# A change to a kernel

A Trainium2 kernel in raw Bass. Each change is traced through the code before it is run; then its result is given, and at the end why.

## The inputs

From the reference program:

~~~python
kernel_name = 'mk_vit_tower_d1_tok_img768_r4_075182'
~~~

The reference program's inputs, by name, type and shape:

~~~text
x: float32 [16, 3, 112, 112]
L0_tok_W_lin: float32 [192, 768]
L0_tok_b_lin: float32 [192]
L0_attn_Wqkv: float32 [576, 192]
L0_attn_Wp: float32 [192, 192]
L0_attn_bp: float32 [192]
L0_attn_w_q: float32 [12, 16]
L0_attn_w_k: float32 [12, 16]
L0_ffn_w_router: float32 [192, 8]
L0_ffn_wi: float32 [8, 192, 768]
L0_ffn_wo: float32 [8, 768, 192]
~~~

## The kernel

This version passes the check below. Parts that the changes do not touch are left out, as marked.

~~~python
from contextlib import ExitStack
import numpy as np
import concourse.bass as bass
from concourse import mybir
F32 = mybir.dt.float32
F32R = mybir.dt.float32r
BF16 = mybir.dt.bfloat16
ALU = mybir.AluOpType
ACT = mybir.ActivationFunctionType
AX = mybir.AxisListType
IMAGES, N_TOK, D = 16, 49, 192
PATCH = 768
KT = PATCH // 128
HEADS, HD = 12, 16
SCALE = float(HD) ** -0.5
EPS = 1e-5
E, F, CAP = 8, 768, 30
G, S = 8, 98
GH = G // 2
TH = GH * S
DA, DB = 128, 64
FT = F // 128
HS = GH * CAP
SLOTS = G * CAP
EC = E * CAP
NB = 12
B_COLS = 4 * N_TOK
A_COLS = 2 * B_COLS
QKV_J = DA + DB + DB + DB
QKV_W = 3 * QKV_J
SMALL = {}
def _place(name, width, at=[0]):
    SMALL[name] = (at[0], width)
    at[0] += width
_place("bias", D)
_place("ident", 128)
_place("eps", 2)
_place("power", 2)
# ... lines 39 to 41 left out
SMALL_FIRST = SMALL["wqk"][0] + SMALL["wqk"][1]
# ... lines 43 to 48 left out
_place("ones", S)
_place("rank", GH * E)
_place("iota", CAP)
SMALL_W = sum(w for _, w in SMALL.values())
WO = F
WEXP = WO + FT * D
def build(nc, x_in, wtok_in, wqkv_in, small_in, wexp_in, wexp_b_in, out):
    ctx = ExitStack()
    with ctx:
        def sb(name, shape, dt=F32, scope=ctx):
            return scope.enter_context(nc.sbuf_tensor(name, shape, dt))
        def sem(name):
            return ctx.enter_context(nc.semaphore(name))
        ps = ctx.enter_context(nc.psum_tensor("ps", [128, 8, 512], F32))
        small = sb("small", [128, SMALL_W])
        def const(name, rows=128):
            at, w = SMALL[name]
            return small[0:rows, at:at + w]
        filler = sb("filler", [128, 512], BF16)
        tri = sb("tri", [S, S], BF16)
        ones = sb("ones", [S, S], BF16)
        blk = sb("blk", [128, 4, 128])
        h = sb("h", [S, G, D])
        xn = sb("xn", [S, G, D])
        stats = sb("stats", [S, G, 6])
        moments = sb("moments", [S, G, 2])
        var = sb("var", [S, G])
        rstd = sb("rstd", [S, G])
        minus_mean = sb("minus_mean", [S, G])
        ln_bias = sb("ln_bias", [S, G])
        ACT_NORMS = (3, 4, 5)
        xn2t_a = sb("xn2t_a", [128, G, S])
        xn2t_b = sb("xn2t_b", [DB, G, S])
        x_lo = sb("x_lo", [S, G, D + DB], F32R)
        shifted = sb("shifted", [S, G, E])
        ex = sb("ex", [S, G, E])
        ex2 = sb("ex2", [S, G, E])
        ranked = sb("ranked", [S, G, E])
        ranked2 = sb("ranked2", [S, G, E])
        chosen = sb("chosen", [S, 2, 2, GH * E], BF16)
        slot2 = sb("slot2", [S, 2, 2, GH * E])
        slot = sb("slot", [S, 2, GH * E])
        gate = sb("gate", [S, 2, 3, GH * E])
        cols = sb("cols", [S, 2, 6, GH])
        disp = sb("disp", [S, G, EC], F32R)
        comb = sb("comb", [S, G, EC])
        comb7 = sb("comb7", [S, G, HS])
        ei = [sb(f"ei_{p}", [128, 2, E, SLOTS], F32R) for p in ("hi", "lo")]
        raw = sb("raw", [128, 2, WEXP])
        raw_b = sb("raw_b", [DB, 2, F])
        w = [sb(f"wexp{i}", [128, 2, WEXP], F32R) for i in range(2)]
        w_b = [sb(f"wexp_b{i}", [128, F], F32R) for i in range(2)]
        early = ExitStack()
        wqkv_hi = sb("wqkv_hi", [128, 2, QKV_W], F32R, early)
        wqkv_lo = sb("wqkv_lo", [128, 2, QKV_W], F32R, early)
        xnt_a = [sb(f"xnt_a_{p}", [128, G * S], F32R, early) for p in ("hi", "lo")]
        xnt_b = sb("xnt_b", [128, G * S], F32R, early)
        acol = sb("acol", [128, 2, 2, 5, NB], F32, early)
        def attention_tensors(half, names):
            return {n: sb(f"{n}{half}", [128, NB, N_TOK], F32, early) for n in names}
        att = [attention_tensors(0, "q"), attention_tensors(1, "")]
        unsplit = ExitStack()
        wqkv = sb("wqkv", [128, 2, QKV_W], F32, unsplit)
        unsplit.close()
        att[0].update(attention_tensors(0, "kvew"))
        embedding = ExitStack()
        x = sb("x", [128, 4, KT, 2 * S], F32, embedding)
        wtok = sb("wtok", [128, KT, D], F32, embedding)
        embedding.close()
        att[1].update(attention_tensors(1, "qkvew"))
        x_hi = sb("x_hi", [S, G, D + DB], F32R, early)
        early.close()
        h_hi = [sb(f"h_hi{i}", [128, FT, SLOTS], F32R) for i in range(2)]
        h_lo = [sb(f"h_lo{i}", [128, FT, SLOTS], F32R) for i in range(2)]
        y = sb("y", [HS, 2, 2, D])
        y_all = sb("y_all", [HS, 2, G, D])
        res = sb("res", [S, G, D])
        combT = sb("combT", [HS, G, 2, S])
        comb7T = sb("comb7T", [HS, G, S])
        y_low = sb("y_low", [HS, 2, D])
        x_loaded = [sem(f"x_loaded{c}") for c in range(5)]
        wtok_loaded = [sem(f"wtok_loaded{c}") for c in range(2)]
        filler_ready = sem("filler_ready")
        small_loaded = sem("small_loaded")
        wqkv_loaded = sem("wqkv_loaded")
        tables_loaded = sem("tables_loaded")
        qkv_hi = sem("qkv_hi")
        qkv_lo = sem("qkv_lo")
        biased = sem("biased")
        cast_ready = sem("cast_ready")
        blk_ready = sem("blk_ready")
        tok_ready = sem("tok_ready")
        added = sem("added")
# ... lines 142 to 166 left out
        tr2_ready = sem("tr2_ready")
        xn2t_ready = sem("xn2t_ready")
        router_ready = sem("router_ready")
        x_hi_ready = sem("x_hi_ready")
# ... lines 171 to 181 left out
        gate_step = sem("gate_step")
        comb_ready = sem("comb_ready")
        ei_hi_psum = sem("ei_hi_psum")
        ei_lo_psum = sem("ei_lo_psum")
        ei_hi_ready = sem("ei_hi_ready")
        ei_lo_ready = [sem(f"ei_lo_ready{i}") for i in range(2)]
        combT_psum = sem("combT_psum")
        combT_ready = sem("combT_ready")
        comb7_zero = sem("comb7_zero")
        comb7_ready = sem("comb7_ready")
        comb7T_psum = sem("comb7T_psum")
        comb7T_ready = sem("comb7T_ready")
        y_low_held = sem("y_low_held")
        wi_loaded = [sem(f"wi_loaded{i}") for i in range(2)]
        wo_loaded = [sem(f"wo_loaded{i}") for i in range(2)]
        wi_hi = sem("wi_hi")
        wi_lo = sem("wi_lo")
        wi_b_lo = sem("wi_b_lo")
        wo_hi = sem("wo_hi")
        wo_lo = sem("wo_lo")
        hid_psum = sem("hid_psum")
        hid_hi = sem("hid_hi")
        hid_lo = sem("hid_lo")
        y_psum = sem("y_psum")
        y_held = sem("y_held")
        y_moved = [sem(f"y_moved{i}") for i in range(2)]
        mix_psum = sem("mix_psum")
        res_ready = sem("res_ready")
        stored = sem("stored")
        block = ctx.enter_context(nc.Block())
        def blocks(bank):
            quads = ps[:, bank:bank + 2, :].rearrange("p b (h c) -> p (b h) c", h=2)[:, 0:NB // 4, 0:B_COLS]
            return quads.rearrange("p b (s n) -> p b s n", n=N_TOK)
        def a_blocks(bank):
            return ps[:, bank, :].rearrange("p (h c) -> p h c", h=2)[:, :, 0:B_COLS]
        def quads(t):
            return t.rearrange("p (b s) n -> p b s n", b=NB // 4)
        def spread(col):
            return col.rearrange("p (b s) -> p b s", b=NB // 4).unsqueeze(3).broadcast_to([128, NB // 4, 4, N_TOK])
        def normed(g, norm):
            p = norm * GH + g // 2
            by_act = [n in ACT_NORMS for n in range(p + 1)]
            return (xn_by_act, xn_by_dve)[not by_act[p]], 2 * (by_act.count(by_act[p]) - 1) + g % 2 + 1
        EMBED_BANK = 0
        TURN_BANK = 2
        PROJ_BANK = {"q": (4, 0), "k": (6, 6), "v": (4, 0)}
        LOGIT_BANK = ((2, 2), (6, 6))
        OUT_BANK = (4, 0)
        DISP_BANK = (4, 6, 2)
        Y_BANK = (6, 0)
        MIX_BANK = 2
        COMBT_BANK = (2, 6)
        COMB7T_BANK = 4
        def y_banks(e):
            bank = Y_BANK[e == E - 1]
            return ps[0:HS, bank:bank + 2, :]
        def dispatched(g, part):
            return ps[:, DISP_BANK[g % 3] + part, 0:2 * EC].rearrange("p (k e c) -> p k e c", k=2, e=E)
        def slots_of(t, g):
            return t[:, :, :, g * CAP:g * CAP + CAP]
        @block.sync
        def _(sp):
            half_k = KT // 2
            wtok_v = wtok_in.rearrange("p (k d) -> p k d", k=KT)
            x_v = x_in.rearrange("c p (k t) -> c p k t", k=KT)
            for k in (0, half_k):
                sp.dma_start(wtok[:, k:k + half_k, :], wtok_v[:, k:k + half_k, :]).then_inc(wtok_loaded[k // half_k], 16)
                sp.dma_start(x[:, 0, k:k + half_k], x_v[0, :, k:k + half_k]).then_inc(x_loaded[k // half_k], 16)
            sp.dma_start(small[:, 0:SMALL_FIRST], small_in[:, 0:SMALL_FIRST]).then_inc(small_loaded, 16)
            sp.dma_start(x[:, 1], x_v[1]).then_inc(x_loaded[2], 16)
            sp.dma_start(wqkv[:].rearrange("p k d -> p (k d)"), wqkv_in).then_inc(wqkv_loaded, 16)
            sp.dma_start(small[:, SMALL_FIRST:], small_in[:, SMALL_FIRST:]).then_inc(tables_loaded, 16)
            sp.dma_start(x[:, 2], x_v[2]).then_inc(x_loaded[3], 16)
            sp.dma_start(x[:, 3], x_v[3]).then_inc(x_loaded[4], 16)
            def load_in(e):
                sp.dma_start(raw[:, e % 2, 0:WO], wexp_in[e, :, 0:WO]).then_inc(wi_loaded[e % 2], 16)
                sp.dma_start(raw_b[:, e % 2, :], wexp_b_in[e]).then_inc(wi_loaded[e % 2], 16)
            def load_out(e):
                sp.dma_start(raw[:, e % 2, WO:WEXP], wexp_in[e, :, WO:WEXP]).then_inc(wo_loaded[e % 2], 16)
            def move_y(e):
                sp.wait_ge(y_held, e + 1)
                dst = y_all[CAP * (e % 4):CAP * (e % 4) + CAP, e // 4].rearrange("c (h g) d -> c h g d", h=2)
                for g in range(GH):
                    sp.dma_start(dst[:, :, g, :], y[g * CAP:g * CAP + CAP, e % 2]).then_inc(y_moved[e % 2], 16)
            for e in range(2):
                load_in(e)
                load_out(e)
            for e in range(2, E):
                sp.wait_ge(wi_hi, e - 1)
                sp.wait_ge(wi_lo, e - 1)
                sp.wait_ge(wi_b_lo, e - 1)
                load_in(e)
                sp.wait_ge(wo_hi, e - 1)
                sp.wait_ge(wo_lo, e - 1)
                load_out(e)
                if e >= 3:
                    move_y(e - 3)
            for e in range(E - 3, E - 1):
# ... lines 280 to 286 left out
        def _(pe):
            def mm(o, a, b, first, last):
                return nc.tensor.matmul(o, a, b, start=first, stop=last)
            def mm3(o, a, b, first, last):
                mm(o, a[0], b[0], first, False)
                mm(o, a[0], b[1], False, False)
                return mm(o, a[1], b[0], False, last)
            def embed(g):
                if g > 0 and g % 2 == 0:
                    pe.wait_ge(x_loaded[g // 2 + 1], 16)
                if g >= 2:
                    pe.wait_ge(added, g - 1)
                for k in range(KT):
                    if g == 0 and k % (KT // 2) == 0:
                        pe.wait_ge(wtok_loaded[k // (KT // 2)], 16)
                        pe.wait_ge(x_loaded[k // (KT // 2)], 16)
                    last = mm(ps[0:S, EMBED_BANK + g % 2, 0:D], x[:, g // 2, k, (g % 2) * S:(g % 2) * S + S],
                              wtok[:, k, :], k == 0, k == KT - 1)
                last.then_inc(tok_ready, 1)
            def transposed(g, done):
                b = TURN_BANK + g % 2
                nc.tensor.transpose(ps[0:DA, b, 0:S], xn[:, g, 0:DA], const("ident", S)[:, 0:S])
                nc.tensor.transpose(ps[0:DB, b, 128:128 + S], xn[:, g, DA:D], const("ident", S)[:, 0:S]).then_inc(done, 1)
            def turn(g):
                pe.wait_ge(*normed(g, 0))
                if g in (4, 5):
                    pe.wait_ge(att_shift[0], 1)
                elif g >= 2:
                    pe.wait_ge(xnt_lo_ready, g - 1)
                transposed(g, tr_ready)
            def project(j, half):
# ... lines 318 to 326 left out
                if half == 0:
                    pe.wait_ge(qkv_lo, 1 if j == "q" else 3)
                w0 = QKV_J * n
                t0 = TH * half
                def product(o, at, tokens, first, last):
                    hi, lo = (t[:, :, w0 + at:w0 + at + 128] for t in (wqkv_hi, wqkv_lo))
                    x_a, x_b = [t[:, tokens] for t in xnt_a], xnt_b[:, tokens]
                    mm3(o, (hi[:, 0, :], lo[:, 0, :]), x_a, first, False)
                    mm(o, hi[:, 1, :], x_b, False, False)
                    return mm(o, lo[:, 1, :], x_b, False, last)
                product(a_blocks(bank), 0, slice(t0, t0 + A_COLS), True, True)
                o = ps[:, bank + 1, 0:B_COLS]
                product(o, DA + DB, slice(t0, t0 + B_COLS), True, False)
                product(o, DA, slice(t0 + B_COLS, t0 + A_COLS), False, True).then_inc(proj_ready[j], 1)
            def logits(stage, half):
                bank = LOGIT_BANK[stage][half]
                if stage == 0:
# ... lines 344 to 346 left out
                    src = att[half]["q"]
                else:
                    pe.wait_ge(proj_held["k"], half + 1)
                    pe.wait_ge(kq_ready, half + 1)
# ... lines 351 to 353 left out
                mm(ps[:, bank + 1, 0:B_COLS], blk[:, 2 * stage + 1, :], src[:, A_COLS:], True,
                   True).then_inc(att_logits[stage], 1)
            def fill(n, bank=7):
                for _ in range(n):
                    mm(ps[:, bank, :], filler[:, 0:128], filler[:], True, True)
            def acc(o, a, b, first, last):
                return nc.tensor.matmul(o, a, b, start=first, stop=last, skip_group_check=True)
            def out_operands(t, g):
                t = t[:].rearrange("p s n -> p (s n)")
                r, c = DB * (g // 2), A_COLS + g % 2 * S
                return t[:, g * S:g * S + S], t[r:r + DB, c:c + S], r
            def residual_q(half):
                bank = OUT_BANK[half]
                pe.wait_ge(proj_held["v"], half + 1)
                for g in range(GH):
                    q_a, q_b, r = out_operands(att[half]["q"], g)
                    o = ps[0:S, bank + g // 2, g % 2 * D:g % 2 * D + D]
                    acc(o[:, 0:DA], q_a, const("ident"), g % 2 == 0, False)
                    acc(o[:, DA:D], q_b, const("ident")[r:r + DB, r:r + DB], False, False)
            def attention_out(half):
                bank = OUT_BANK[half]
                pe.wait_ge(u_ready, half + 1)
                for g in range(GH):
                    o = ps[0:S, bank + g // 2, g % 2 * D:g % 2 * D + D]
                    u_a, u_b, r = out_operands(att[half]["w"], g)
                    acc(o, u_a, const("wp_a"), False, False)
                    last = acc(o, u_b, const("wp_b")[r:r + DB, :], False, g % 2 == 1)
                    if g % 2 == 1:
                        last.then_inc(attn_out, 1)
            def turn2(g):
                pe.wait_ge(*normed(g, 1))
                if g < 2:
                    pe.wait_ge(att_shift[0], 2)
                else:
                    pe.wait_ge(xn2t_ready, g - 1)
                transposed(g, tr2_ready)
            def router(p):
                for gg in (2 * p, 2 * p + 1):
                    pe.wait_ge(xn2t_ready, gg + 1)
                    at = gg % GH * E
                    o = ps[0:S, OUT_BANK[p // 2], at:at + E]
                    mm(o, xn2t_a[:, gg, :], const("router_a"), True, False)
                    last = mm(o, xn2t_b[:, gg, :], const("router_b", DB), False, True)
                last.then_inc(router_ready, 1)
            def cumulate(half):
                bank = OUT_BANK[half] + 1
                pe.wait_ge(first_ready, half + 1)
                mm(ps[0:S, bank, 0:GH * E], tri[:], chosen[:, half, 0, :], True, True)
                mm(ps[0:S, bank, GH * E:2 * GH * E], ones[:], chosen[:, half, 0, :], True, False)
                pe.wait_ge(choice_ready, half + 1)
                mm(ps[0:S, bank, GH * E:2 * GH * E], tri[:], chosen[:, half, 1, :], False, True).then_inc(cum_ready, 1)
            def dispatch(g):
                pe.wait_ge(x_lo_ready, g // 2 + 1)
                pe.wait_ge(disp_ready, g // 2 + 1)
                if g == 0:
                    pe.wait_ge(cum_used, 1)
                elif g == 2:
                    pe.wait_ge(xn2t_ready, G)
                elif g >= 3:
                    pe.wait_ge(ei_hi_ready, g - 2)
                    pe.wait_ge(ei_lo_ready[(g - 3) // GH], (g - 3) % GH + 1)
                for i, (part, done) in enumerate(((x_hi, ei_hi_psum), (x_lo, ei_lo_psum))):
                    for c in range(2):
                        last = mm(ps[:, DISP_BANK[g % 3] + i, c * EC:c * EC + EC], part[:, g, c * 128:c * 128 + 128],
                                  disp[:, g, :], True, True)
                    last.then_inc(done, 1)
            def turn_comb(half):
                pe.wait_ge(comb_ready, half + 1)
                if half == 0:
                    pe.wait_ge(xn2t_ready, G)
                else:
                    pe.wait_ge(cum_used, 2)
                for q in range(4):
                    g = GH * half + q
                    b = COMBT_BANK[half] + q // 2
                    for s in range(2):
                        c = (q % 2 * 2 + s) * 128
                        rows = (HS, HS - CAP)[s]
                        last = nc.tensor.transpose(ps[0:rows, b, c:c + S], comb[:, g, s * HS:s * HS + rows],
                                                   const("ident", S)[:, 0:S])
                last.then_inc(combT_psum, 1)
            def turn_comb7():
                pe.wait_ge(comb7_ready, 2)
                for g in range(G):
                    last = nc.tensor.transpose(ps[0:HS, COMB7T_BANK + g // GH, g % GH * 128:g % GH * 128 + S],
                                               comb7[:, g, :], const("ident", S)[:, 0:S])
                last.then_inc(comb7T_psum, 1)
            def expert_in(e, pairs=range(FT // 2)):
                pe.wait_ge(wi_hi, e + 1)
                pe.wait_ge(wi_lo, e + 1)
                pe.wait_ge(wi_b_lo, e + 1)
                buf = e % 2
                for pair in pairs:
                    for t in range(2):
                        f = 2 * pair + t
                        o = ps[:, 3 * buf + pair, t * SLOTS:t * SLOTS + SLOTS]
                        mm3(o, [w[buf][:, p, f * 128:f * 128 + 128] for p in range(2)], [p[:, 0, e, :] for p in ei], True, False)
                        mm(o, w_b[buf][:, f * 128:f * 128 + 128], ei[0][:, 1, e, :], False, False)
                        last = mm(o, w_b[buf][:, f * 128:f * 128 + 128], ei[1][:, 1, e, :], False, True)
                    last.then_inc(hid_psum, 1)
            def expert_out(e, buf):
                pe.wait_ge(wo_hi, e + 1)
                pe.wait_ge(wo_lo, e + 1)
                pe.wait_ge(hid_hi, 3 * (e + 1))
                pe.wait_ge(hid_lo, 3 * (e + 1))
                for half in range(2):
                    bank = ps[0:HS, Y_BANK[e == E - 1] + half, 0:2 * D]
                    for f in range(FT):
                        cols = slice(half * HS, half * HS + HS)
                        wo = w[buf][:, :, WO + f * D:WO + f * D + D]
                        acc(bank.rearrange("p (h d) -> p h d", h=2), h_hi[buf][:, f, cols], wo, f == 0, False)
                        last = acc(bank[:, 0:D], h_lo[buf][:, f, cols], wo[:, 0, :], False, f == FT - 1)
                last.then_inc(y_psum, 1)
            def mixed(g):
                return ps[0:S, MIX_BANK + g // 2, g % 2 * 256:g % 2 * 256 + D]
            pe.wait_ge(filler_ready, 1)
            fill(11)
            embed(0)
            embed(1)
            embed(2)
            embed(3)
            pe.wait_ge(small_loaded, 16)
            turn(0)
            turn(1)
            embed(4)
            turn(2)
            turn(3)
            embed(5)
            project("q", 0)
            project("k", 0)
            logits(0, 0)
            embed(6)
# ... lines 486 to 492 left out
            residual_q(0)
            project("q", 1)
            project("k", 1)
            logits(0, 1)
            project("v", 1)
            pe.wait_ge(tables_loaded, 16)
            attention_out(0)
            residual_q(1)
            logits(1, 1)
            pe.wait_ge(att_shift[1], 2)
            fill(3)
            pe.wait_ge(att_exp[1], 2)
            fill(5)
            turn2(0)
            turn2(1)
            fill(2)
            attention_out(1)
            turn2(2)
            turn2(3)
            router(0)
            router(1)
            fill(4)
            turn2(4)
            turn2(5)
            fill(1)
            router(2)
            fill(2)
            turn2(6)
            turn2(7)
            fill(1)
            router(3)
            pe.wait_ge(cast_ready, 2)
            cumulate(0)
            fill(3, 7)
            dispatch(0)
            pe.wait_ge(route_shift, 2)
            fill(1, 0)
            dispatch(1)
            fill(4, 0)
            cumulate(1)
            fill(2, 0)
            dispatch(2)
            fill(1, 0)
            dispatch(3)
            dispatch(4)
            dispatch(5)
            fill(1, 0)
            dispatch(6)
            fill(1, 0)
            dispatch(7)
            pe.wait_ge(ei_hi_ready, G)
            pe.wait_ge(ei_lo_ready[0], GH)
            pe.wait_ge(ei_lo_ready[1], GH)
            turn_comb(0)
            expert_in(0, (0,))
            turn_comb7()
            expert_in(0, (1,))
            turn_comb(1)
            pe.wait_ge(combT_ready, 1)
            expert_in(0, (2,))
            for e in range(E - 1):
                if e == 0:
                    pe.wait_ge(comb7T_ready, 1)
                else:
                    pe.wait_ge(hid_lo, 3 * e)
                expert_in(e + 1)
                if e == 0:
                    pe.wait_ge(combT_ready, 2)
                else:
                    pe.wait_ge(y_held, e)
                expert_out(e, e % 2)
            pe.wait_ge(hid_lo, 3 * E)
            pe.wait_ge(y_moved[0], 16 * GH * 2)
            pe.wait_ge(y_moved[1], 16 * GH * 2)
            for g in range(G):
                acc(mixed(g), combT[:, g, 0, :], y_all[:, 0, g, :], g % 2 == 0, False)
            expert_out(E - 1, (E - 1) % 2)
            pe.wait_ge(y_moved[0], 16 * GH * 4)
            pe.wait_ge(y_moved[1], 16 * GH * 3)
            n = HS - CAP
            for g in range(G):
                acc(mixed(g), combT[0:n, g, 1, :], y_all[0:n, 1, g, :], False, False)
            pe.wait_ge(y_held, E)
            for g in range(G):
                last = acc(mixed(g), comb7T[:, g, :], y[:, (E - 1) % 2, g // GH, :], False, g % 2 == 1)
                if g % 2 == 1:
                    last.then_inc(mix_psum, 1)
        @block.scalar
        def _(act):
            def copy_turned(g, ready, to_a, to_b, bank, done, count):
                act.wait_ge(ready, count)
                nc.scalar.activation(to_a, ps[0:DA, bank, 0:S], ACT.Copy)
                nc.scalar.activation(to_b, ps[0:DB, bank, 128:128 + S], ACT.Copy).then_inc(done, 1)
            def hold(j, half):
                bank = PROJ_BANK[j][half]
                act.wait_ge(proj_ready[j], half + 1)
                nc.scalar.activation(quads(att[half][j][:]), blocks(bank), ACT.Copy).then_inc(proj_held[j], 1)
            def att_exps(stage, half):
                act.wait_ge(att_shift[stage], half + 1)
                e = att[half]["e"]
                nc.scalar.activation(e[:], e[:], ACT.Exp).then_inc(att_exp[stage], 1)
            def turned1(g):
                bank, cols = TURN_BANK + g % 2, slice(g * S, g * S + S)
                act.wait_ge(tr_ready, g + 1)
                nc.scalar.activation(xnt_a[0][:, cols], ps[0:DA, bank, 0:S], ACT.Copy)
                nc.scalar.activation(xnt_b[0:DB, cols], ps[0:DB, bank, 128:128 + S], ACT.Copy).then_inc(xnt_hi_ready, 1)
            def split_qkv(j):
                cols = slice(QKV_J * j, QKV_J * j + QKV_J)
                nc.scalar.activation(wqkv_hi[:, :, cols], wqkv[:, :, cols], ACT.Copy).then_inc(qkv_hi, 1)
            def turned2(g):
                copy_turned(g, tr2_ready, xn2t_a[:, g, :], xn2t_b[:, g, :], TURN_BANK + g % 2, xn2t_ready, g + 1)
            def norm_apply(p):
                act.wait_ge(ln_bias_ready, p - ACT_NORMS[0] + 1)
                for i in range(2):
                    g = 2 * (p % GH) + i
                    nc.scalar.activation(xn[:, g, :], h[:, g, :], ACT.Identity, bias=ln_bias[:, g:g + 1],
                                         scale=rstd[:, g:g + 1]).then_inc(xn_by_act, 1)
            def split_x(p):
                act.wait_ge(*normed(2 * p + 1, 1))
                gs = slice(2 * p, 2 * p + 2)
                nc.scalar.activation(x_hi[:, gs, 0:D], xn[:, gs, :], ACT.Copy)
                nc.scalar.activation(x_hi[:, gs, D:], xn[:, gs, DA:], ACT.Copy).then_inc(x_hi_ready, 1)
            def route_exps(half):
                act.wait_ge(route_shift, half + 1)
                gs = slice(GH * half, GH * half + GH)
                nc.scalar.activation(ex[:, gs, :], shifted[:, gs, :], ACT.Exp).then_inc(route_exp, 1)
            def slots_hi(g):
                act.wait_ge(ei_hi_psum, g + 1)
                nc.scalar.activation(slots_of(ei[0], g), dispatched(g, 0), ACT.Copy).then_inc(ei_hi_ready, 1)
            def slots_lo(g):
                act.wait_ge(ei_lo_psum, g + 1)
                nc.scalar.activation(slots_of(ei[1], g), dispatched(g, 1), ACT.Copy).then_inc(ei_lo_ready[0], 1)
            def split_in(e):
                act.wait_ge(wi_loaded[e % 2], 2 * 16 * (e // 2 + 1))
                if e >= 2:
                    act.wait_ge(hid_psum, 3 * (e - 1))
                nc.scalar.activation(w_b[e % 2][0:DB, :], raw_b[:, e % 2, :], ACT.Copy)
                nc.scalar.activation(w[e % 2][:, 0, 0:WO], raw[:, e % 2, 0:WO], ACT.Copy).then_inc(wi_hi, 1)
            def split_out(e):
                act.wait_ge(wo_loaded[e % 2], 16 * (e // 2 + 1))
                if e >= 2:
                    act.wait_ge(y_psum, e - 1)
                nc.scalar.activation(w[e % 2][:, 0, WO:WEXP], raw[:, e % 2, WO:WEXP], ACT.Copy).then_inc(wo_hi, 1)
            def hidden_hi(e, pairs=range(FT // 2)):
                for pair in pairs:
                    act.wait_ge(hid_psum, 3 * e + pair + 1)
                    if e >= 2 and pair == 0:
                        act.wait_ge(y_psum, e - 1)
                    nc.scalar.activation(h_hi[e % 2][:, 2 * pair:2 * pair + 2, :],
                                         ps[:, 3 * (e % 2) + pair, 0:2 * SLOTS].rearrange("p (t s) -> p t s", t=2),
                                         ACT.Relu).then_inc(hid_hi, 1)
            def turned_comb(half):
                act.wait_ge(combT_psum, half + 1)
                for s in range(2):
                    rows = (HS, HS - CAP)[s]
                    src = ps[0:rows, COMBT_BANK[half]:COMBT_BANK[half] + 2, :]
                    src = src.rearrange("p b (g e s) -> p b g e s", g=2, e=2)[:, :, :, s, 0:S]
                    dst = combT[0:rows, GH * half:GH * half + GH, s, :].rearrange("p (b g) s -> p b g s", b=2)
                    last = nc.scalar.activation(dst, src, ACT.Copy)
                last.then_inc(combT_ready, 1)
            def turned_comb7():
                act.wait_ge(comb7T_psum, 1)
                src = ps[0:HS, COMB7T_BANK:COMB7T_BANK + 2, :].rearrange("p b (g s) -> p b g s", g=GH)[:, :, :, 0:S]
                nc.scalar.activation(comb7T[:].rearrange("p (b g) s -> p b g s", b=2), src, ACT.Copy)\
                    .then_inc(comb7T_ready, 1)
            def low_y(e):
                act.wait_ge(y_psum, e + 1)
                if e >= 1:
                    act.wait_ge(y_held, e)
                nc.scalar.activation(y_low[:], y_banks(e)[:, :, D:2 * D], ACT.Copy).then_inc(y_low_held, 1)
# ... lines 663 to 720 left out
        def _(dve):
            def norm_stats(p):
                g0 = 2 * (p % GH)
                for i in range(2):
                    (embedded, attended)[p // GH](g0 + i)
                for i in range(2):
                    dve.wait_ge(added, 2 * p + i + 1)
                    nc.vector.bn_stats(stats[:, g0 + i, :], h[:, g0 + i, :]).then_inc(ln_stats, 1)
                for i in range(2):
                    dve.wait_ge(ln_stats, 2 * p + i + 1)
                    nc.vector.bn_aggr(moments[:, g0 + i, :], stats[:, g0 + i, :]).then_inc(ln_moments, 1)
            def norm_apply(p):
                dve.wait_ge(ln_rstd, p + 1)
                for i in range(2):
                    g = 2 * (p % GH) + i
                    nc.vector.tensor_scalar(xn[:, g, :], h[:, g, :], moments[:, g, 0:1], rstd[:, g:g + 1],
                                            ALU.subtract, ALU.mult).then_inc(xn_by_dve, 1)
            def turned1(g):
                bank, cols = TURN_BANK + g % 2, slice(g * S, g * S + S)
                dve.wait_ge(xnt_hi_ready, g + 1)
                nc.vector.tensor_tensor(xnt_a[1][:, cols], ps[0:DA, bank, 0:S], xnt_a[0][:, cols].bitcast(F32), ALU.subtract)
                nc.vector.tensor_tensor(xnt_b[DB:128, cols], ps[0:DB, bank, 128:128 + S], xnt_b[0:DB, cols].bitcast(F32),
                                        ALU.subtract).then_inc(xnt_lo_ready, 1)
            def embedded(g):
                dve.wait_ge(tok_ready, g + 1)
                nc.vector.tensor_tensor(h[:, g, :], ps[0:S, EMBED_BANK + g % 2, 0:D], const("bias", S), ALU.add).then_inc(added, 1)
            def attended(g):
                dve.wait_ge(attn_out, g // 2 + 1)
                dve.wait_ge(biased, g // 2 + 1)
                bank = OUT_BANK[g // GH] + g % GH // 2
                nc.vector.tensor_tensor(h[:, g, :], ps[0:S, bank, g % 2 * D:g % 2 * D + D], h[:, g, :],
                                        ALU.add).then_inc(added, 1)
            def col(half, stage, n):
                return acol[:, half, stage, n, :]
            def softmax_shift(stage, half):
                lg, e = blocks(LOGIT_BANK[stage][half]), att[half]["e"]
                dve.wait_ge(att_logits[stage], half + 1)
                nc.vector.tensor_reduce(col(half, stage, 0).rearrange("p (b s) -> p b s", b=NB // 4), lg, AX.X,
                                        ALU.max).then_inc(att_max[stage], 1)
                dve.wait_ge(att_max[stage], half + 1)
                if stage == 1:
                    dve.wait_ge(att_weighted[0], half + 1)
                nc.vector.tensor_tensor(quads(e[:]), lg, spread(col(half, stage, 0)), ALU.subtract)\
                    .then_inc(att_shift[stage], 1)
            def softmax_sum(stage, half):
                dve.wait_ge(att_exp[stage], half + 1)
                nc.vector.tensor_reduce(col(half, stage, 1), att[half]["e"][:], AX.X, ALU.add).then_inc(att_sum[stage], 1)
                dve.wait_ge(att_sum[stage], half + 1)
                nc.vector.reciprocal(col(half, stage, 3), col(half, stage, 1)).then_inc(att_rsum[stage], 1)
            def softmax_mean(stage, half):
                dve.wait_ge(att_weighted[stage], half + 1)
                nc.vector.tensor_reduce(col(half, stage, 2), att[half]["w"][:], AX.X, ALU.add).then_inc(att_wsum[stage], 1)
                dve.wait_ge(att_wsum[stage], half + 1)
                dve.wait_ge(att_rsum[stage], half + 1)
                nc.vector.tensor_tensor(col(half, stage, 4), col(half, stage, 2), col(half, stage, 3), ALU.mult)\
                    .then_inc(att_glob[stage], 1)
                dve.wait_ge(att_glob[stage], half + 1)
                src, done = (("k", kq_ready), ("v", u_ready))[stage]
                dve.wait_ge(proj_held[src], half + 1)
                nc.vector.tensor_tensor(quads(att[half]["w"][:]), quads(att[half][src][:]),
                                        spread(col(half, stage, 4)), ALU.mult).then_inc(done, 1)
            steps = [0]
            def step(ins):
                steps[0] += 1
                ins.then_inc(route_step, 1)
                dve.wait_ge(route_step, steps[0])
            def per_group(c):
                return c.unsqueeze(2).broadcast_to([S, GH, E])
            def route_shifts(half):
                gs = slice(GH * half, GH * half + GH)
                lg = ps[0:S, OUT_BANK[half], 0:GH * E].rearrange("p (g e) -> p g e", g=GH)
                dve.wait_ge(router_ready, 2 * (half + 1))
                step(nc.vector.tensor_reduce(cols[:, half, 0, :], lg, AX.X, ALU.max))
                nc.vector.tensor_tensor(shifted[:, gs, :], lg, per_group(cols[:, half, 0, :]), ALU.subtract)\
                    .then_inc(route_shift, 1)
            def flat(t):
                return t.rearrange("p g e -> p (g e)")
            def route_first(half):
                gs = slice(GH * half, GH * half + GH)
                rank = const("rank", S)
                rank3 = rank.rearrange("p (g e) -> p g e", g=GH)
                first = chosen[:, half, 0, :].rearrange("p (g e) -> p g e", g=GH)
                dve.wait_ge(route_exp, half + 1)
                step(nc.vector.scalar_tensor_tensor(flat(ranked[:, gs, :]), flat(ex[:, gs, :]), 1.0, rank, ALU.is_ge, ALU.mult))
                step(nc.vector.tensor_reduce(cols[:, half, 3, :], ranked[:, gs, :], AX.X, ALU.max))
                nc.vector.tensor_tensor(first, rank3, per_group(cols[:, half, 3, :]), ALU.is_equal).then_inc(first_ready, 1)
                nc.vector.tensor_reduce(cols[:, half, 1, :], ex[:, gs, :], AX.X, ALU.add)
            def route_second(half):
                gs = slice(GH * half, GH * half + GH)
                rank3 = const("rank", S).rearrange("p (g e) -> p g e", g=GH)
                second = chosen[:, half, 1, :].rearrange("p (g e) -> p g e", g=GH)
                dve.wait_ge(first_ready, half + 1)
                step(nc.vector.scalar_tensor_tensor(flat(ex2[:, gs, :]), chosen[:, half, 0, :], -2.0, flat(ex[:, gs, :]),
                                                    ALU.mult, ALU.add))
                step(nc.vector.tensor_reduce(cols[:, half, 4, :], ex2[:, gs, :], AX.X, ALU.max))
                step(nc.vector.tensor_tensor(ranked2[:, gs, :], ex2[:, gs, :], per_group(cols[:, half, 4, :]), ALU.is_equal))
                step(nc.vector.tensor_tensor(ranked[:, gs, :], ranked2[:, gs, :], rank3, ALU.mult))
                step(nc.vector.tensor_reduce(cols[:, half, 5, :], ranked[:, gs, :], AX.X, ALU.max))
                nc.vector.tensor_tensor(second, rank3, per_group(cols[:, half, 5, :]), ALU.is_equal).then_inc(choice_ready, 1)
                nc.vector.reciprocal(cols[:, half, 2, :], cols[:, half, 1, :]).then_inc(rsum_ready, 1)
            def route_slots(half):
# ... lines 822 to 824 left out
                nc.vector.tensor_tensor(slot2[:, half].rearrange("p c n -> p (c n)"), chosen[:, half].rearrange("p c n -> p (c n)"),
                                        cum, ALU.mult).then_inc(cum_used, 1)
                dve.wait_ge(cum_used, half + 1)
                nc.vector.tensor_tensor(slot[:, half, :], slot2[:, half, 0, :], slot2[:, half, 1, :], ALU.add).then_inc(slot_ready, 1)
                dve.wait_ge(slot_ready, half + 1)
                for p in range(2):
                    g0 = GH * half + 2 * p
                    n = 2 * E
                    nc.vector.tensor_tensor(
                        disp[:, g0:g0 + 2, :].rearrange("p g (e c) -> p (g e) c", e=E),
                        slot[:, half, p * n:p * n + n].unsqueeze(2).broadcast_to([S, n, CAP]),
                        const("iota", S).unsqueeze(1).broadcast_to([S, n, CAP]), ALU.is_equal).then_inc(disp_ready, 1)
            def slots_lo(g):
                dve.wait_ge(ei_lo_psum, g + 1)
                nc.vector.tensor_copy(slots_of(ei[1], g), dispatched(g, 1)).then_inc(ei_lo_ready[1], 1)
            def hidden_lo(e):
                for pair in range(FT // 2):
                    dve.wait_ge(hid_hi, 3 * e + pair + 1)
                    if e >= 2 and pair == 0:
                        dve.wait_ge(y_psum, e - 1)
                    nc.vector.scalar_tensor_tensor(
                        h_lo[e % 2][:, 2 * pair:2 * pair + 2, :].rearrange("p t s -> p (t s)"),
                        ps[:, 3 * (e % 2) + pair, 0:2 * SLOTS], 0.0,
                        h_hi[e % 2][:, 2 * pair:2 * pair + 2, :].rearrange("p t s -> p (t s)").bitcast(F32),
                        ALU.max, ALU.subtract).then_inc(hid_lo, 1)
            def split_in_b(e):
                dve.wait_ge(wi_hi, e + 1)
                nc.vector.tensor_tensor(w_b[e % 2][DB:128, :], raw_b[:, e % 2, :], w_b[e % 2][0:DB, :].bitcast(F32),
                                        ALU.subtract).then_inc(wi_b_lo, 1)
            def hold_y(e):
                dve.wait_ge(y_low_held, e + 1)
                if e >= 2:
                    dve.wait_ge(y_moved[e % 2], 16 * GH * (e // 2))
                nc.vector.tensor_tensor(y[:, e % 2], y_banks(e)[:, :, 0:D], y_low[:], ALU.add).then_inc(y_held, 1)
            nc.vector.memset(filler[:], 1.0).then_inc(filler_ready, 1)
            dve.wait_ge(small_loaded, 16)
            at = SMALL["wqk"][0]
            for j in range(4):
                nc.vector.tensor_scalar(blk[:, j, :], const("mask"), small[:, at + j:at + j + 1], SCALE, ALU.mult,
                                        ALU.mult).then_inc(blk_ready, 1)
            norm_stats(0)
            norm_apply(0)
# ... lines 867 to 894 left out
            dve.wait_ge(tables_loaded, 16)
            nc.vector.tensor_copy(tri[:], const("tri", S)).then_inc(cast_ready, 1)
            nc.vector.tensor_copy(ones[:], const("ones", S)).then_inc(cast_ready, 1)
            norm_stats(6)
            norm_stats(7)
# ... lines 900 to 919 left out
            for p in range(4):
                dve.wait_ge(mix_psum, p + 1)
                nc.vector.tensor_tensor(res[:, 2 * p:2 * p + 2, :],
                                        ps[0:S, MIX_BANK + p, :].rearrange("p (g d) -> p g d", g=2)[:, :, 0:D],
                                        h[:, 2 * p:2 * p + 2, :], ALU.add).then_inc(res_ready, 1)
        @block.gpsimd
        def _(pool):
            def inverse_std(p):
                gs = slice(2 * (p % GH), 2 * (p % GH) + 2)
                pool.wait_ge(ln_moments, 2 * p + 2)
                nc.gpsimd.tensor_tensor(var[:, gs], moments[:, gs, 1], const("eps", S), ALU.add).then_inc(ln_var, 1)
                if p in ACT_NORMS:
                    nc.gpsimd.tensor_tensor(minus_mean[:, gs], moments[:, gs, 0], const("minus", S), ALU.mult).then_inc(ln_minus, 1)
                pool.wait_ge(ln_var, p + 1)
                nc.gpsimd.tensor_tensor(rstd[:, gs], var[:, gs], const("power", S), ALU.pow).then_inc(ln_rstd, 1)
                if p in ACT_NORMS:
                    pool.wait_ge(ln_minus, p - ACT_NORMS[0] + 1)
                    pool.wait_ge(ln_rstd, p + 1)
                    nc.gpsimd.tensor_tensor(ln_bias[:, gs], minus_mean[:, gs], rstd[:, gs], ALU.mult).then_inc(ln_bias_ready, 1)
            def weigh(stage, half):
                pool.wait_ge(att_exp[stage], half + 1)
                src = "qk"[stage]
                pool.wait_ge(proj_held[src], half + 1)
                if stage == 1:
                    pool.wait_ge(att_logits[1], half + 1)
                nc.gpsimd.tensor_tensor(att[half]["w"][:], att[half]["e"][:], att[half][src][:], ALU.mult)\
                    .then_inc(att_weighted[stage], 1)
            def split_qkv(j):
                cols = slice(QKV_J * j, QKV_J * j + QKV_J)
                pool.wait_ge(qkv_hi, j + 1)
                nc.gpsimd.tensor_tensor(wqkv_lo[:, :, cols], wqkv[:, :, cols], wqkv_hi[:, :, cols].bitcast(F32),
                                        ALU.subtract).then_inc(qkv_lo, 1)
            def bias(p):
                pool.wait_ge(*normed(2 * p + 1, 0))
                gs = slice(2 * p, 2 * p + 2)
                nc.gpsimd.tensor_tensor(h[:, gs, :], h[:, gs, :], const("bp", S).unsqueeze(1).broadcast_to([S, 2, D]),
                                        ALU.add).then_inc(biased, 1)
            def split(e, hi, done, a, b):
                pool.wait_ge(hi, e + 1)
                nc.gpsimd.tensor_tensor(w[e % 2][:, 1, a:b], raw[:, e % 2, a:b], w[e % 2][:, 0, a:b].bitcast(F32),
                                        ALU.subtract).then_inc(done, 1)
            def split_in(e):
                split(e, wi_hi, wi_lo, 0, WO)
            def split_out(e):
                split(e, wo_hi, wo_lo, WO, WEXP)
            def split_x(p):
                pool.wait_ge(x_hi_ready, p + 1)
                gs = slice(2 * p, 2 * p + 2)
                nc.gpsimd.tensor_tensor(x_lo[:, gs, 0:D], xn[:, gs, :], x_hi[:, gs, 0:D].bitcast(F32), ALU.subtract)
                nc.gpsimd.tensor_tensor(x_lo[:, gs, D:], xn[:, gs, DA:], x_hi[:, gs, D:].bitcast(F32), ALU.subtract)\
                    .then_inc(x_lo_ready, 1)
            def gates(half):
                gs = slice(GH * half, GH * half + GH)
                n = GH * E
                pool.wait_ge(rsum_ready, half + 1)
                pool.wait_ge(choice_ready, half + 1)
                nc.gpsimd.tensor_tensor(gate[:, half, 0, :], chosen[:, half, 0, :], chosen[:, half, 1, :], ALU.add)\
                    .then_inc(gate_step, 1)
                nc.gpsimd.tensor_tensor(gate[:, half, 1, :].rearrange("p (g e) -> p g e", g=GH), ex[:, gs, :],
                                        cols[:, half, 2, :].unsqueeze(2).broadcast_to([S, GH, E]), ALU.mult)\
                    .then_inc(gate_step, 1)
                pool.wait_ge(gate_step, 3 * half + 2)
                nc.gpsimd.tensor_tensor(gate[:, half, 2, :], gate[:, half, 0, :], gate[:, half, 1, :], ALU.mult)\
                    .then_inc(gate_step, 1)
                pool.wait_ge(gate_step, 3 * half + 3)
                pool.wait_ge(disp_ready, 2 * half + 2)
                nc.gpsimd.tensor_tensor(comb[:, gs, :].rearrange("p g (e c) -> p (g e) c", e=E),
                                        disp[:, gs, :].rearrange("p g (e c) -> p (g e) c", e=E).bitcast(F32),
                                        gate[:, half, 2, :].unsqueeze(2).broadcast_to([S, n, CAP]), ALU.mult)\
                    .then_inc(comb_ready, 1)
                pool.wait_ge(comb_ready, half + 1)
                own = comb7[:, gs, :].rearrange("p g n -> p (g n)")
                for g in range(GH):
                    at = g * (HS + CAP)
                    last = nc.gpsimd.tensor_copy(own[:, at:at + CAP], comb[:, GH * half + g, EC - CAP:EC])
                last.then_inc(comb7_ready, 1)
            nc.gpsimd.memset(comb7[:], 0.0).then_inc(comb7_zero, 1)
            pool.wait_ge(comb7_zero, 1)
            pool.wait_ge(small_loaded, 16)
            inverse_std(0)
            split_qkv(0)
            inverse_std(1)
            split_qkv(1)
            split_qkv(2)
            inverse_std(2)
            pool.wait_ge(tables_loaded, 16)
            bias(0)
            bias(1)
            weigh(0, 0)
            inverse_std(3)
            bias(2)
            weigh(1, 0)
            bias(3)
            split_in(0)
            weigh(0, 1)
            split_out(0)
            inverse_std(4)
            weigh(1, 1)
            inverse_std(5)
            split_x(0)
            inverse_std(6)
            inverse_std(7)
            split_x(1)
            split_in(1)
            split_x(2)
            split_x(3)
            gates(0)
            gates(1)
            for e in range(E - 1):
                if e + 2 < E:
                    split_in(e + 2)
                split_out(e + 1)
def kernel(**inputs):
    import concourse.bacc as _bacc
    from concourse.bass_utils import run_bass_kernel_spmd as _run
    a = {k: np.asarray(v) for k, v in inputs.items()}
    f32 = np.float32
    xi = a["x"].reshape(IMAGES, 3, 7, 16, 7, 16).transpose(3, 5, 1, 0, 2, 4).reshape(KT, 128, 4, 2 * S)
    xi = np.ascontiguousarray(xi.transpose(2, 1, 0, 3)).reshape(4, 128, KT * 2 * S)
    wt = np.ascontiguousarray(a["L0_tok_W_lin"].T.reshape(KT, 128, D).transpose(1, 0, 2)).reshape(128, KT * D)
    wq = a["L0_attn_Wqkv"].T
    wqkv = np.zeros((128, 2, QKV_W), f32)
    for k, rows in enumerate((slice(0, DA), slice(DA, D))):
        n = rows.stop - rows.start
        for j in range(3):
            at = QKV_J * j
            wqkv[:n, k, at:at + DA] = wq[rows, D * j:D * j + DA]
            wqkv[:n, k, at + DA + DB:at + DA + 2 * DB] = wq[rows, D * j + DA:D * j + D]
    wqkv[DB:, 1] = wqkv[:DB, 1]
    small = np.zeros((128, SMALL_W), f32)
    def put(name, value):
        at, w = SMALL[name]
        value = np.asarray(value)
        small[:value.shape[0], at:at + w] = value
    put("bias", np.broadcast_to(a["L0_tok_b_lin"], (128, D)))
    head = np.arange(128) // HD
    put("bp", np.broadcast_to(a["L0_attn_bp"], (128, D)))
    put("mask", (head[:, None] == head[None, :]).astype(f32))
    wqv, wkv = a["L0_attn_w_q"].reshape(D), a["L0_attn_w_k"].reshape(D)
    put("wqk", np.stack([wqv[:DA], np.tile(wqv[DA:], 2), wkv[:DA], np.tile(wkv[DA:], 2)], axis=1))
    put("ident", np.eye(128, dtype=f32))
    wp = a["L0_attn_Wp"].T
    put("wp_a", wp[:DA])
# ... lines 1063 to 1067 left out
    put("rank", np.broadcast_to(np.tile(E - np.arange(E, dtype=f32), GH), (S, GH * E)))
    put("iota", np.broadcast_to(np.arange(1, CAP + 1, dtype=f32), (S, CAP)))
    put("eps", np.full((S, 2), EPS, f32))
    put("power", np.full((S, 2), -0.5, f32))
# ... lines 1072 to 1080 left out
    args = [nc.dram_tensor(k, v.shape, F32, kind="ExternalInput").ap() for k, v in arrays.items()]
    out = nc.dram_tensor("out_0_dram", (IMAGES * N_TOK, D), F32, kind="ExternalOutput").ap()
# ... lines 1083 to 1086 left out
~~~

## The check

Each version is built for the chip and then run in the instruction-level simulator with its race detector on. The run must end, and the outputs must be finite and agree with the reference within bounds. A version can fail by a data race, a semaphore race, a deadlock, NaN or inf, wrong values, a read of memory that it has not written, or a refusal by the build. The simulator fills memory that was never written with NaN and refuses most reads of bytes that still belong to an earlier tile.

## Change 1, to the kernel above

~~~diff
--- before.py
+++ after.py
@@ -92,7 +92,7 @@
         cols = sb("cols", [S, 2, 6, GH])
         disp = sb("disp", [S, G, EC], F32R)
         comb = sb("comb", [S, G, EC])
-        comb7 = sb("comb7", [S, G, HS])
+        comb7 = sb("comb7", [S, 2, GH * (HS + CAP)])
         ei = [sb(f"ei_{p}", [128, 2, E, SLOTS], F32R) for p in ("hi", "lo")]
         raw = sb("raw", [128, 2, WEXP])
         raw_b = sb("raw_b", [DB, 2, F])
@@ -230,7 +230,7 @@
         DISP_BANK = (4, 6, 2)
         Y_BANK = (6, 0)
         MIX_BANK = 2
-        COMBT_BANK = (2, 6)
+        COMBT_BANK = (0, 6)
         COMB7T_BANK = 4
         def y_banks(e):
             bank = Y_BANK[e == E - 1]
@@ -420,8 +420,6 @@
             def turn_comb(half):
                 pe.wait_ge(comb_ready, half + 1)
                 if half == 0:
-                    pe.wait_ge(xn2t_ready, G)
-                else:
                     pe.wait_ge(cum_used, 2)
                 for q in range(4):
                     g = GH * half + q
@@ -436,7 +434,7 @@
                 pe.wait_ge(comb7_ready, 2)
                 for g in range(G):
                     last = nc.tensor.transpose(ps[0:HS, COMB7T_BANK + g // GH, g % GH * 128:g % GH * 128 + S],
-                                               comb7[:, g, :], const("ident", S)[:, 0:S])
+                                               comb7[:, g // GH, g % GH * HS:g % GH * HS + HS], const("ident", S)[:, 0:S])
                 last.then_inc(comb7T_psum, 1)
             def expert_in(e, pairs=range(FT // 2)):
                 pe.wait_ge(wi_hi, e + 1)
@@ -536,19 +534,18 @@
             dispatch(3)
             dispatch(4)
             dispatch(5)
-            fill(1, 0)
+            turn_comb(0)
             dispatch(6)
-            fill(1, 0)
             dispatch(7)
+            fill(1, 3)
             pe.wait_ge(ei_hi_ready, G)
             pe.wait_ge(ei_lo_ready[0], GH)
             pe.wait_ge(ei_lo_ready[1], GH)
-            turn_comb(0)
+            pe.wait_ge(combT_ready, 1)
             expert_in(0, (0,))
             turn_comb7()
             expert_in(0, (1,))
             turn_comb(1)
-            pe.wait_ge(combT_ready, 1)
             expert_in(0, (2,))
             for e in range(E - 1):
                 if e == 0:
@@ -987,12 +984,10 @@
                                         disp[:, gs, :].rearrange("p g (e c) -> p (g e) c", e=E).bitcast(F32),
                                         gate[:, half, 2, :].unsqueeze(2).broadcast_to([S, n, CAP]), ALU.mult)\
                     .then_inc(comb_ready, 1)
-                pool.wait_ge(comb_ready, half + 1)
-                own = comb7[:, gs, :].rearrange("p g n -> p (g n)")
-                for g in range(GH):
-                    at = g * (HS + CAP)
-                    last = nc.gpsimd.tensor_copy(own[:, at:at + CAP], comb[:, GH * half + g, EC - CAP:EC])
-                last.then_inc(comb7_ready, 1)
+                own = comb7[:, half, :].rearrange("p (g n) -> p g n", g=GH)[:, :, 0:CAP]
+                last_gate = gate[:, half, 2, :].rearrange("p (g e) -> p g e", g=GH)[:, :, E - 1:E]
+                nc.gpsimd.tensor_tensor(own, disp[:, gs, EC - CAP:EC].bitcast(F32), last_gate.broadcast_to([S, GH, CAP]),
+                                        ALU.mult).then_inc(comb7_ready, 1)
             nc.gpsimd.memset(comb7[:], 0.0).then_inc(comb7_zero, 1)
             pool.wait_ge(comb7_zero, 1)
             pool.wait_ge(small_loaded, 16)
~~~

### Trace

1. The diff, hunk by hunk.
 - `comb7` changes from `[S, G, HS]` to `[S, 2, GH * (HS + CAP)]`: 1200 fp32 per partition, up from 960.
 - `COMBT_BANK` changes from `(2, 6)` to `(0, 6)`: half 0 of the comb transposes moves to PSUM banks 0 and 1.
 - `turn_comb`: half 0 waits on `cum_used` 2 instead of `xn2t_ready` G, and half 1 keeps only `comb_ready`.
 - `turn_comb7`: a new slice of `comb7`.
 - PE order: `turn_comb(0)` moves between `dispatch(5)` and `dispatch(6)`, two `fill(1, 0)` go, `fill(1, 3)` comes after `dispatch(7)`, and `pe.wait_ge(combT_ready, 1)` moves ahead of `expert_in(0, (0,))`.
 - Pool `gates`: four copies out of `comb` and their `comb_ready` wait become one `tensor_tensor` on `disp` and `gate`.

2. Space for `comb7`. Taking each `small` name at the width of its use, SMALL_W is 1308, or 5232 bytes.
 - From `filler` to `cols`: 1024+392+2048+12288+384+6272+8192+1280+1984 = 33864.
 - `disp`, `comb`, `comb7`: 7680+7680+4800 = 20160. `ei` 30720, `raw` 15360, `raw_b` 6144, `w` 30720, `w_b` 6144. The base is 148344.
 - Early peak, with `x` and `wtok` live: 15360+6272+3136+960+2352+9408+23424 = 60912. The late set needs 55488.
 - The peak is about 209256 bytes. The Trainium skill's SBUF page gives about 208 KiB usable, 212992. About 3.7 KB is left, more than small paddings would take. It fits.

3. Layout of `comb7`. The write view is `"p (g n) -> p g n"` with n = 150, columns 0:30, so a half gets offsets 0, 150, 300, 450 with 30 columns each. The reads for g % 4 = 0, 1, 2, 3 start at 0, 120, 240, 360 and take 120 columns. Within them the data sits at 0, 30, 60, 90, which is the old placement (old `at = g * (HS + CAP)`). The rest is zero from `nc.gpsimd.memset(comb7[:], 0.0)`, which covers all 1200 columns and is followed by `pool.wait_ge(comb7_zero, 1)`. No unwritten byte is read.

4. The new Pool instruction. `disp[:, gs, EC - CAP:EC].bitcast(F32)` is [98, 4, 30]; `last_gate.broadcast_to([S, GH, CAP])` has the same shape with step 0; the output has the same shape. All lie in SBUF, which suits GpSimd. Is `gate[:, half, 2]` complete? `pool.wait_ge(gate_step, 3 * half + 3)` precedes it, and `disp_ready` 2 * half + 2 covers both halves of `disp`. The dropped `comb_ready` wait guarded a read of `comb` that no longer exists. The product equals the last 30 columns of `comb`. `comb7_ready` still rises once per half, to 2. This closes.

5. Can the earlier `turn_comb(0)` hang? It needs `comb_ready` 1 and `cum_used` 2. `dispatch(4)` already waited `disp_ready` 3, whose increment follows DVE's `dve.wait_ge(cum_used, half + 1)` for half 1, so `cum_used` is already 2. `gates(0)` needs `disp_ready` 2, `rsum_ready`, `choice_ready` and earlier Pool work, none of it after `dispatch(5)` on PE. No cycle in the printed lines.

6. Are banks 0 and 1 free at that point? Bank 0 held the half 1 router logits, whose DVE read is covered by `pe.wait_ge(route_shift, 2)`. Bank 1 held `cumulate(1)`, whose reader increments `cum_used` to 2. The fills into bank 0 are on PE itself. After the transposes ACT reads banks 0 and 1; `dispatch(6)` uses 4, 5 and `dispatch(7)` uses 6, 7. `expert_in(0, (0,))` writes bank 0 only after `combT_ready` 1. Closed. ACT's own queue order is left out, so whether ACT reaches `turned_comb(0)` before `hidden_hi(0, ...)` is not shown.

7. Does the SBUF under `combT` still have readers? Relative to the early base, `combT` is at 44544..50816; its half 0 is 44544..47680, over `att[1]` `e` and `w`. Their last readers precede or are `attention_out(1)` on PE, before the `combT_psum` increment. Half 1 reaches `x_hi` for g = 0, 1, read by `dispatch(0)` and `dispatch(1)`, also earlier on PE. Closed.

8. `turn_comb(1)` uses banks 6, 7. It lost `cum_used` 2, which `turn_comb(0)` now waits on PE first. `dispatch(7)` used banks 6, 7, and `ei_hi_ready` G with both `ei_lo_ready` at GH comes before. Closed.

9. The added `fill(1, 3)`. `mm(ps[:, bank, :], filler[:, 0:128], filler[:], True, True)` overwrites all 512 columns of bank 3 on 128 partitions. Who last used bank 3? `DISP_BANK = (4, 6, 2)`:
 - `dispatch(5)`: 5 % 3 = 2, so banks 2 (hi) and 3 (lo).
 - `dispatch(6)`: 4, 5. `dispatch(7)`: 6, 7.
 So bank 3 holds `dispatched(5, 1)`, read by `slots_lo(5)` after `ei_lo_psum` 6.

10. Is that read finished before the fill? PE waits between `dispatch(5)` and the fill, besides `x_lo_ready` 4 and `disp_ready` 4 in the two dispatches, neither of which follows `slots_lo(5)`:
 - `turn_comb(0)`: `comb_ready` 1, `cum_used` 2; neither follows `slots_lo(5)`.
 - `dispatch(6)`: `ei_hi_ready` 4, `ei_lo_ready[0]` 4, for g up to 3.
 - `dispatch(7)`: `ei_hi_ready` 5, and `ei_lo_ready[(7 - 3) // 4]` = `ei_lo_ready[1]` at (4 % 4) + 1 = 1, which is g = 4.
 The increment of `slots_lo(5)` is `ei_lo_ready[1]` 2. The first wait covering it is `pe.wait_ge(ei_lo_ready[1], GH)`, and that line stands after `fill(1, 3)`.

11. Does anything else order the pair? `tensor_copy(slots_of(ei[1], g), dispatched(g, 1))` for g = 5 starts after `dispatch(5)` and `slots_lo(4)`. The fill starts after `slots_lo(4)` and `dispatch(7)`. Both are released by the same events and nothing links them. The removed fills wrote bank 0, which no dispatch uses. The Trainium skill's PSUM page says a TensorE write and a VectorE read in one bank × quadrant at the same time is a collision error, and that banks need a semaphore guard. The fill would also replace the lo slots of group 5 if it landed first.

12. Remaining: `expert_in(0, (2,))` writes bank 2 after the `ei` waits, and `turn_comb7` uses 4, 5 after the same waits. Both closed.

13. Weighing. The `comb7` rewrite, its space, the move to banks 0 and 1 and the semaphore counts hold in the printed lines. `fill(1, 3)` against DVE's read of `dispatched(5, 1)` in bank 3 has no ordering on any schedule; whether values also spoil depends on timing. A deadlock through ACT's left-out order is only possible, and it would come later. The forecast is a data race on PSUM bank 3.

Verdict before the run: it fails with a data race (chance of passing: 6 in 100).

### Result

The version failed with a data race.

~~~text
PsumBankConflict: PSUM bank conflict (core 0): PE WRITE(ps) and the earlier DVE READ(ps) both use PSUM bank 3, partitions 0-31, and nothing orders them: the earlier instruction is DVE instruction #146 and engine PE is only synchronized with DVE instructions through #145.
Prior Instruction I-1703 : DVE TensorCopy wait:S[ei_lo_psum]>=6 out=[dt.float32r@ei_lo_set+150:[[3840, 128], [240, 16], [1, 30]]] in=[dt.float32@ps_set+1536:[[4096, 128], [1, 480]]]  update:S[ei_lo_ready1]++1
Current Instruction I-593 :  PE Matmult out=[dt.float32@ps_set+1536:[[4096, 128], [1, 512]]] in=[dt.bfloat16@filler_set:[[512, 128], [1, 512]], dt.bfloat16@filler_set:[[512, 128], [1, 128]]] start_tensor_calc=True stop_tensor_calc=True tile_size=(128, 128) tile_position=(0, 0) 
~~~

## Trying a fix

Step 10 names it: I-593 is `fill(1, 3)`; I-1703, DVE #146, is `slots_lo(5)` (offset 150 = 5 * 30). PE knows DVE only through #145. The repair can supply `ei_lo_ready[1]` 2 before the fill; waiting there keeps the fill ahead of the three full waits.

~~~diff
--- before.py
+++ after.py
@@ -538,4 +538,5 @@
             dispatch(6)
             dispatch(7)
+            pe.wait_ge(ei_lo_ready[1], 2)
             fill(1, 3)
             pe.wait_ge(ei_hi_ready, G)
~~~

Count 2 of `ei_lo_ready[1]` is the increment of `slots_lo(5)`, so its read of bank 3 ends before the fill writes. It needs only `dispatch(5)`, issued earlier on PE, so the wait adds no cycle; later increments come from DVE in order. No space changes. The remaining risk is likely ACT's left-out order: `turned_comb(0)` must precede `hidden_hi` of expert 0, or the moved `combT_ready` wait deadlocks. A pass is favoured. Chance of passing: 87 in 100.

The patched version passed the check.

The pass confirms that waiting for `ei_lo_ready[1]` 2 orders the fill after DVE's read (not run on a chip). It cures the fault with no more order than the pair needs, and gives up only the fill's overlap with `slots_lo(5)`.

"It needs only `dispatch(5)`" is too narrow: the copy also follows `slots_lo(4)` in DVE's queue, which `dispatch(7)` waited for. The forecast's risk guessed at ACT's left-out order; no deadlock showed.

## Why change 1 failed

The rule, in the message and the Trainium skill's PSUM page, is that two engines may not use one bank and quadrant unordered. Before the change the fills here wrote bank 0, and the next write to bank 3, by `turn_comb(0)`, stood after the three full `ei` waits.

A chip can be harmed (not run): that page reports an overlap of TensorE write and VectorE read as a collision error, status 1004, with mostly wrong data.

The trace in hindsight. Steps 9 and 10 decided it, and both hold: bank 3 belongs to `dispatch(5)`, and only g = 4 is covered before the fill.

Step 4 is false in "covers both halves of `disp`": for half 0 the wait is 2, which covers groups 0 to 3, all that half reads. Step 11 is false in "released by the same events": the copy needs `dispatch(5)`, while the fill also follows `dispatch(6)` and `dispatch(7)`. Neither changes the finding.

Step 6 left ACT's order open, on left-out lines, and step 13 named a possible deadlock. The patched version keeps that order and the early `turn_comb(0)` and passed, so the simulator does not show it. The space sum of step 2 recounts to 209256.

To carry over. When an instruction that uses a PSUM bank, such as a filler matmul, is added or moved, find the accesses of other engines to the same bank and quadrant, reads and writes alike, and check that waits order it against each of them. For an earlier read, a wait that covers that very read must stand before the new write, not after it.
